# A change to a kernel

A Trainium2 kernel in raw Bass. Each change is traced through the code before it is run; then its result is given, and at the end why.

## The inputs

From the reference program:

~~~python
kernel_name = 'mk_xattn_seq_d4_seqx_r8_3a2d96'
~~~

The reference program's inputs, by name, type and shape:

~~~text
x: float32 [8, 100, 128]
ctx_1024: float32 [8, 1444, 128]
mask_Bx1xSxS2_bf0: bool [8, 1, 100, 1444]
L0_xattn_wq: float32 [128, 128]
L0_xattn_wk: float32 [128, 128]
L0_xattn_wv: float32 [128, 128]
L0_xattn_wo: float32 [128, 128]
L0_xattn_bo: float32 [128]
L0_xattn_gq: float32 [128]
L0_xattn_gkv: float32 [128]
L1_xattn_Wq: float32 [128, 128]
L1_xattn_bq: float32 [128]
L1_xattn_Wk: float32 [128, 128]
L1_xattn_bk: float32 [128]
L1_xattn_Wv: float32 [128, 128]
L1_xattn_bv: float32 [128]
L1_xattn_Wo: float32 [128, 128]
L1_xattn_bo: float32 [128]
L1_xattn_gamma: float32 [128]
L1_xattn_beta: float32 [128]
L2_xattn_Wq: float32 [128, 128]
L2_xattn_bq: float32 [128]
L2_xattn_Wk: float32 [128, 128]
L2_xattn_bk: float32 [128]
L2_xattn_Wv: float32 [128, 128]
L2_xattn_bv: float32 [128]
L2_xattn_W1: float32 [512, 128]
L2_xattn_b1: float32 [512]
L2_xattn_W2: float32 [128, 512]
L2_xattn_b2: float32 [128]
L2_xattn_ln_g: float32 [128]
L2_xattn_ln_b: float32 [128]
L3_xattn_Wq: float32 [128, 128]
L3_xattn_bq: float32 [128]
L3_xattn_Wk: float32 [128, 128]
L3_xattn_bk: float32 [128]
L3_xattn_Wv: float32 [128, 128]
L3_xattn_bv: float32 [128]
L3_xattn_ln_gamma: float32 [128]
L3_xattn_ln_beta: float32 [128]
~~~

## The kernel

This version passes the check below. Parts that the changes do not touch are left out, as marked.

~~~python
from contextlib import ExitStack
import numpy as np
import concourse.bass as bass
from concourse import mybir
F32 = mybir.dt.float32
F16 = mybir.dt.float16
BF16 = mybir.dt.bfloat16
U8 = mybir.dt.uint8
I32 = mybir.dt.int32
ALU = mybir.AluOpType
ACT = mybir.ActivationFunctionType
AX = mybir.AxisListType.X
B, S, D = 8, 100, 128
KEYS = 1444
H, DH = 16, 8
T, HT = 4, 4
QW = HT * S
FF = 512
NCH = 12
LONG = KEYS - (KEYS // NCH) * NCH
ROWS = [KEYS // NCH + (c < LONG) for c in range(NCH)]
COL = [sum(ROWS[:c]) for c in range(NCH + 1)]
SPANS = [(0, 4, ROWS[0]), (4, NCH, ROWS[4])]
GROUPS = [range(0, 4), range(4, 8), range(8, 12)]
SCALE = float(DH) ** -0.5
# ... lines 26 to 32 stand in the diff
TWO_ONES = float(np.ones(2, np.float16).view(np.float32)[0])
ROW = {n: i for i, n in enumerate(
    ["gq", "bo0", "bv1", "bo1", "g1", "b1", "bv2", "g2", "b2", "ff2", "bv3", "g3", "b3"])}
COLC = {n: i for i, n in enumerate(["gkv", "bk1", "bk2", "bk3", "bq2", "ffb0", "ffb1", "ffb2", "ffb3"])}
NG = [3, 3, 0, 3]
STEPS = [T * NCH, T * NCH, 0, T * NCH]
EPS = [1e-6, 1e-5, 1e-5, 1e-6]
NSTEP = NCH * T
AT = {"ct0": 0, "ct1": 3, "ct2": 6, "O": 7, "k0": 9, "OT": 11, "k1": 12, "wo": 14, "k2": 15, "xT": 17, "q": 19,
      "v0": 22, "v1": 24, "v2": 26, "mk0": 28, "mk1": 30, "mk2": 32, "mt0": 36, "mt1": 37, "mn": 41}
# ... lines 43 to 53 stand in the diff
ACC_AT = 3
class Unit:
    def __init__(self, layer, batch):
        self.L, self.batch = layer, batch
        self.par = batch % 2
        self.third = (B * (layer if layer < 2 else 2) + batch) % 3
    def rows_of(self, tile):
        return tile[:, self.batch, :]
def build(nc, ctx_in, x_in, mask_in, w_qkv, w_o, w_1, w_2, rows_in, cols_in, bq_in, headmask_in, heads_in, ident_in,
          causal_in, out):
    with ExitStack() as es:
        def sb(name, shape, dt=F32):
            return es.enter_context(nc.sbuf_tensor(name, shape, dt))
        def psum(name, banks=1):
            return es.enter_context(nc.psum_tensor(name, [128, 512 * banks], F32))
        wq = sb("wq", [128, 4, T, PARTS])
        wk = sb("wk", [128, 4, D])
        wv = sb("wv", [128, 4, D])
        wo = sb("wo", [128, 2, D])
        w1 = sb("w1", [128, FF])
        w2 = sb("w2", [128, FF // 128, D])
        wq16 = sb("wq16", [128, 2, 4, T, PARTS], F16)
        wk16 = sb("wk16", [128, 2, 4, D], F16)
        wv16 = sb("wv16", [128, 2, 4, D], F16)
        rows = sb("rows", [S, len(ROW), D])
        cols = sb("cols", [128, len(COLC)])
        bq = sb("bq", [PARTS, 4, T])
        bqs = sb("bqs", [PARTS, 4, T])
        headmask = sb("headmask", [PARTS, 3])
        headmask16 = sb("headmask16", [PARTS, 2], F16)
        ident = sb("ident", [128, 128])
        ident16 = sb("ident16", [128, 128], F16)
# ... lines 86 to 88 left out
        heads = sb("heads", [128, H])
        bq2 = sb("bq2", [128, 1])
# ... lines 91 to 94 left out
        maskflag = sb("maskflag", [1, 1], I32)
# ... lines 96 to 100 left out
        maskmax = sb("maskmax", [128, 2, NCH, S], BF16)
# ... lines 102 to 106 left out
        ctf = sb("ctf", [128, KEYS])
        ct = sb("ct", [128, 2, 2, KEYS], F16)
        kf = sb("kf", [128, KEYS])
        kp = sb("kp", [128, 2, KEYS], F16)
        krep = sb("krep", [PARTS, 2, T, KEYS], F16)
        vx = sb("vx", [128, 2, NCH * PAIRS, VW])
        xcur = sb("xcur", [S, D])
        xT = sb("xT", [128, 2, S], F16)
        qf = sb("qf", [PARTS, T, S])
        qs = sb("qs", [PARTS, T, S], F16)
        qx = sb("qx", [PARTS, 3, T, 2, S], F16)
        mx = sb("mx", [128, 2, T * QW], F16)
        mneg = sb("mneg", [S, H], F16)
        mrow = sb("mrow", [H, S], F16)
        probs = sb("probs", [128, PR, QW])
        osb = sb("osb", [128, QW])
        osum = sb("osum", [S, 2, H])
        oatt = sb("oatt", [S, 2, D])
        oT = sb("oT", [128, S])
# ... lines 126 to 133 left out
        cx2 = sb("cx2", [128, 2, S])
        k2 = sb("k2", [128, S])
        q2 = sb("q2", [128, S])
        v2 = sb("v2", [S, H, DH + 1])
        kbd2 = sb("kbd2", [128, H, S])
        sc2 = sb("sc2", [S, H, S])
        max2 = sb("max2", [S, H])
        pT2 = sb("pT2", [S, H, S])
        att2 = sb("att2", [S, D])
        aT2 = sb("aT2", [128, S])
        hT = sb("hT", [128, FF // 128, S])
        outsb = sb("outsb", [S, D])
        kept = nc.dram_tensor("kept", (2, 128, 2, KEYS), F16, kind="Internal").ap()
# ... lines 147 to 153 stand in the diff
            "ctx_loaded": [32, 32, 0, 32], "row_power": [1, 0, 0, 0], "ctx_normal": [1, 0, 0, 0],
            "ct_filled": G, "ct_read": G, "ct_lo": G, "k_filled": G, "k_read": G, "k_lo": G,
            "x_copied": one, "xT_filled": one, "x_hi": one, "x_lo": one, "q_filled": one, "q_read": one,
            "q_parts": one, "q_spread": one, "v_filled": G, "v_ready": G,
# ... lines 158 to 160 left out
            "m_ready": [2, 2, 0, 2], "mn_filled": one, "mrow_ready": one, "mrow_in": [32, 32, 0, 32],
            "sexp_ready": STEPS, "probs_ready": STEPS, "pv_done": STEPS,
            "acc_copied": one, "o_filled": one, "o_read": one, "o_normal": [0, 1, 0, 0], "oT_filled": no2,
            "oT_ready": no2, "wo_filled": no2, "wo_read": no2,
# ... lines 165 to 172 left out
        for name, per in {"nat2_in": 32, "cx2_filled": 1, "cx2_read": 1, "kqv2_filled": 1, "kqv2_read": 1,
                          "kbd2_ready": 1, "s2_filled": 4, "s2_read": 4, "max2_ready": 1, "less2_ready": 1,
                          "exp2_ready": 1, "pt2_filled": 4, "pt2_read": 4, "o2_filled": 1, "o2_read": 1,
                          "var2_ready": 1, "rstd2_ready": 1, "att2_ready": 1, "at2_filled": 1, "at2_read": 1,
                          "h2_filled": 1, "h2_read": 4, "w2_filled": 1, "w2_read": 1, "x2_next": 1, "own_2": 7}.items():
            PER[name] = [0, 0, per, 0]
        setup_names = ["const_in", "pool_ready", "ones_ready", "acc_zero", "wk_ready", "x_ready", "rest_ready", "x_power", "x_root", "setup",
                       "mask_in_all", "mask_counted", "flag_filled", "flag_ready"]
        sem = {name: es.enter_context(nc.semaphore(name)) for name in list(PER) + setup_names}
        READ = {"xT": ("x_lo", 1), "q": ("q_read", 1), "mn": ("mrow_ready", 1), "O": ("o_read", 1),
                "mt0": ("m_ready", 1), "mt1": ("m_ready", 2), "OT": ("oT_ready", 1), "wo": ("wo_read", 1), "cx2": ("cx2_read", 1), "kqv2": ("kqv2_read", 1),
                "o2": ("o2_read", 1), "at2": ("at2_read", 1), "h2": ("h2_read", 4), "w2": ("w2_read", 1)}
        for t in range(T):
            READ[f"s2{t}"] = ("s2_read", t + 1)
            READ[f"pt2{t}"] = ("pt2_read", t + 1)
        for g in range(3):
            READ[f"ct{g}"] = ("ct_read", g + 1)
            READ[f"k{g}"] = ("k_read", g + 1)
            READ[f"v{g}"] = ("v_ready", g + 1)
            READ[f"mk{g}"] = ("mask_ready", g + 1)
# ... lines 193 to 200 left out
        def max_tile(s, j):
            u, i = (s.top, j + LEAD) if j + LEAD < NSTEP else (s.prep, j + LEAD - NSTEP)
            return (u, i) if u is not None else None
        class Stage:
            def __init__(self, load=None, prep=None, top=None, exp=None, post=None):
                self.load, self.prep, self.top, self.exp, self.post = load, prep, top, exp, post
                self.att2, self.ff2 = [Unit(2, u.batch) if u is not None and u.L == 3 else None
# ... lines 208 to 211 left out
            return Stage(unit(n + 3), unit(n + 2), unit(n + 1), unit(n), unit(n - 1))
        def pipeline(units, run, first=-3, last=None):
            n = first
            last = len(units) if last is None else last
# ... lines 216 to 224 stand in the diff
                if use == "flag":
                    pe.wait_ge(sem["flag_ready"], 1)
                else:
                    pe.wait_ge(*at(READ[use][0], u, READ[use][1]))
# ... lines 229 to 233 left out
        def _(sp):
# ... lines 235 to 239 left out
            def load(u):
                src = batch_of(ctx_in, u)
# ... lines 242 to 244 left out
                sp.dma_start(nat[0:full, :, :], src[0:full * NCH * D].rearrange("(p c d) -> p c d", c=NCH, d=D)
                             ).then_inc(sem["ctx_loaded"], 16)
                sp.dma_start(nat[full:full + 1, 0:LONG, :], src[full * NCH * D:KEYS * D].rearrange("(b c d) -> b c d", b=1, d=D)
                             ).then_inc(sem["ctx_loaded"], 16)
            def load2(u):
                src = batch_of(ctx_in, u)
# ... lines 251 to 254 left out
                sp.dma_start(nat2[:, :], src[0:S * D].rearrange("(s d) -> s d", d=D)).then_inc(sem["nat2_in"], 16)
            def keep_keys(u, g):
                _, c0, n, _ = groups()[g]
                sp.wait_ge(*at("k_lo", u, g + 1))
                sp.wait_ge(*at(f"krep_in{g}", u, PER[f"krep_in{g}"][u.L] * -1))
                sp.dma_start(kept[u.par, :, :, c0:c0 + n], kp[:, :, c0:c0 + n]).then_inc(sem[f"k_kept{g}"], 16)
            def replicate(u, g, before, steps):
                _, c0, n, _ = groups()[g]
# ... lines 263 to 267 left out
                for i in range(2):
                    for j, part in enumerate((0, 0, 1)):
# ... lines 270 to 281 left out
            def maximum_row(u):
                sp.wait_ge(*at("mrow_ready", u, 1))
                for i in range(2):
                    at_row = STRIP * i + KROWS
                    sp.dma_start(qx[at_row:at_row + 1, u.third, :, :, :].rearrange("o t f s -> o (t f) s"),
                                 mrow[H // 2 * i:H // 2 * i + H // 2, :]).then_inc(sem["mrow_in"], 16)
            def store(u):
                dst = batch_of(out, u)
# ... lines 290 to 293 left out
            def stage(s, n):
# ... lines 295 to 300 left out
                if s.prep is not None and s.prep.L == 1:
                    src = batch_of(mask_in, s.prep)
# ... lines 303 to 318 left out
            def load_constants():
                for dst, src in ((ident[:, :], ident_in[0]), (xall[:, :, :], x_in.rearrange("b s d -> s b d")),
# ... lines 321 to 328 left out
                    sp.dma_start(dst, src).then_inc(sem["const_in"], 16)
# ... lines 330 to 338 left out
        def _(pool):
            def low_part(u, g, src, dst, reads, done):
                _, c0, n, _ = groups()[g]
# ... lines 342 to 357 left out
            def spread(u, before):
                if before is not None:
                    pool.wait_ge(*at("sexp_ready", before, NSTEP))
# ... lines 361 to 366 left out
            def squares(u):
                pool.wait_ge(*at("ctx_loaded", u, 32))
                for c0, c1, r in SPANS:
                    last = pool.tensor_tensor(sq[0:r, c0:c1, :], nat[0:r, c0:c1, :], nat[0:r, c0:c1, :], ALU.mult)
                last.then_inc(sem["squares_ready"], 1)
            def normalise(u):
                pool.wait_ge(*at("row_power", u, 1))
                for c0, c1, r in SPANS:
                    last = pool.tensor_tensor(rinv[0:r, c0:c1], ssq[0:r, c0:c1], half[0:r, c0:c1], ALU.pow)
                last.then_inc(sem["own_rinv"], 1)
                pool.wait_ge(*at("own_rinv", u, 1))
                for c0, c1, r in SPANS:
                    last = pool.tensor_tensor(nat[0:r, c0:c1, :], nat[0:r, c0:c1, :],
                                              rinv[0:r, c0:c1].unsqueeze(2).broadcast_to([r, c1 - c0, D]), ALU.mult)
                last.then_inc(sem["ctx_normal"], 1)
            def stage(s, n):
                if s.prep is not None:
                    for g in range(3):
                        low_part(s.prep, g, ctf, ct[:, s.prep.par], "ct_read", "ct_lo")
                if s.att2 is not None:
                    spread2(s.att2)
                if s.prep is not None:
                    for g in range(3):
                        low_part(s.prep, g, kf, kp, "k_read", "k_lo")
# ... lines 391 to 403 left out
            for i in range(2):
                pool.memset(vx[:, i, :, :], 0.0).then_inc(sem["pool_ready"], 1)
                pool.wait_ge(sem["pool_ready"], 2 + 2 * i)
                pool.memset(vx[:, i, :, :].rearrange("p a (f e) -> p a f e", f=2)[:, :, :, DH:DH + 1], 1.0
                            ).then_inc(sem["pool_ready"], 1)
                pool.wait_ge(sem["pool_ready"], 3 + 2 * i)
            pool.memset(v2[:, :, DH:DH + 1], 1.0).then_inc(sem["pool_ready"], 1)
            pool.wait_ge(sem["x_power"], 1)
            pool.tensor_tensor(rinvx[:, :], ssqx[:, :], half[0:S, 0:B], ALU.pow).then_inc(sem["x_root"], 1)
            pipeline(UNITS, stage, first=-2)
# ... lines 414 to 422 stand in the diff
                               at("ctx_loaded", u, PER["ctx_loaded"][u.L]))
                ps = begin(f"ct{g}", u)
                chunks, c0, _, r = groups()[g]
                for c in chunks:
                    to = chunk(c)[0] - c0
                    last = pe.transpose(ps[:, to:to + r], nat[0:r, c, :], ident[0:r, 0:r])
                last.then_inc(sem["ct_filled"], 1)
            def keys(u, g):
# ... lines 431 to 434 left out
                _, c0, n, _ = groups()[g]
                for j, (w, c) in enumerate(((0, 0), (0, 1), (1, 0))):
                    last = pe.matmul(ps[:, 0:n], wk16[:, w, u.L, :], ct[:, u.par, c, c0:c0 + n], start=(j == 0),
                                     stop=(j == 2))
                last.then_inc(sem["k_filled"], 1)
            def vals(u, g):
# ... lines 441 to 443 left out
                for i, c in enumerate(groups()[g][0]):
                    c0, r = chunk(c)
                    for j, (w, p) in enumerate(((0, 0), (1, 0), (0, 1))):
                        last = pe.matmul(ps[0:r, D * i:D * i + D], ct[:, u.par, p, c0:c0 + r], wv16[:, w, u.L, :],
                                         start=(j == 0), stop=(j == 2))
                last.then_inc(sem["v_filled"], 1)
            def mask(u, g):
                if g == 0:
                    pe.wait_ge(*at("mask_copied", u, 1))
                ps = begin(f"mk{g}", u)
# ... lines 454 to 457 left out
            def inputs(u):
                pe.wait_ge(*at("x_copied", u, 1))
                ps = begin("xT", u)
                pe.transpose(ps[:, 0:S], xcur[:, :], ident[0:S, 0:S]).then_inc(sem["xT_filled"], 1)
            def queries(u):
                pe.wait_ge(*at("x_lo", u, 1))
                ps = begin("q", u)
                for t in range(T):
                    for j, (w, p) in enumerate(((0, 0), (0, 1), (1, 0))):
                        last = pe.matmul(ps[0:PARTS, S * t:S * t + S], wq16[:, w, u.L, t, :], xT[:, p, :],
# ... lines 468 to 473 left out
            def max_product(u, j, a, masks):
                c, tp, i = tile_of(j)
                c0, r = chunk(c)
                if a == 0:
# ... lines 478 to 483 left out
                    pe.wait_ge(*at("smax_used", u, j - MR + 1))
# ... lines 485 to 493 left out
            def maxima(u, i):
                n = chunk(0)[1]
                pe.wait_ge(*at("smax_used", u, NSTEP))
# ... lines 497 to 508 left out
            def exp_product(u, j, a, masks):
                c, tp, i = tile_of(j)
                c0, r = chunk(c)
                if a == 0:
# ... lines 513 to 516 left out
                    pe.wait_ge(*at("probs_ready", u, j - SR + 1))
# ... lines 518 to 526 left out
                    last.then_inc(sem["sexp_ready"], 1)
            def values(u, j):
# ... lines 529 to 535 left out
                if VALUES_AT[j] >= NSTEP and j % TOGETHER == 0:
                    pe.wait_ge(*at("probs_ready", u, j + TOGETHER))
                for a in range(2):
                    q = 2 * a + i
                    last = pe.matmul(acc[32 * q:32 * q + VW, 2 * S * tp:2 * S * tp + 2 * S],
                                     vx[0:r, u.par, PAIRS * c + 2 * (2 * tp + a) + i, :],
                                     probs[0:r, j % PR, 2 * S * a:2 * S * a + 2 * S],
                                     start=(c == 0 and tp == 0), stop=(c == NCH - 1), skip_group_check=True)
                last.then_inc(sem["pv_done"], 1)
            def output(u):
                pe.wait_ge(*at("acc_copied", u, 1))
                ps = begin("O", u)
# ... lines 548 to 550 left out
            def output_back(u):
                pe.wait_ge(*at("o_normal" if u.L else "o_read", u, 1))
                ps = begin("OT", u)
                pe.transpose(ps[:, 0:S], oatt[:, 0, :], ident[0:S, 0:S]).then_inc(sem["oT_filled"], 1)
            def project(u):
                pe.wait_ge(*at("oT_ready", u, 1))
                ps = begin("wo", u)
                pe.matmul(ps[0:S, 0:D], oT[:, :], wo[:, u.L, :], start=True, stop=True).then_inc(sem["wo_filled"], 1)
            def context_input2(u):
                pe.wait_ge(*at("nat2_in", u, 32))
                ps = begin("cx2", u)
                pe.transpose(ps[:, 0:S], nat2[:, :], ident[0:S, 0:S])
                pe.transpose(ps[:, S:2 * S], x2[:, :], ident[0:S, 0:S]).then_inc(sem["cx2_filled"], 1)
            def keys_queries_values2(u):
                pe.wait_ge(*at("cx2_read", u, 1))
                ps = begin("kqv2", u)
                pe.matmul(ps[:, 0:S], wk[:, 2, :], cx2[:, 0, :], start=True, stop=True)
                for t in range(T):
                    pe.matmul(ps[32 * t:32 * t + 32, S:2 * S], wq[:, 2, t, 0:32], cx2[:, 1, :], start=True, stop=True)
                pe.matmul(ps[0:S, 2 * S:2 * S + D], cx2[:, 0, :], wv[:, 2, :], start=True, stop=True
                          ).then_inc(sem["kqv2_filled"], 1)
            def scores2(u, t):
                if t == 0:
                    pe.wait_ge(*at("kbd2_ready", u, 1))
                ps = begin(f"s2{t}", u)
                pe.matmul(ps[0:S, 0:QW], q2[:, :], kbd2[:, HT * t:HT * t + HT, :].rearrange("p h s -> p (h s)"),
                          start=True, stop=True).then_inc(sem["s2_filled"], 1)
            def transposed2(u, t):
                if t == 0:
                    pe.wait_ge(*at("exp2_ready", u, 1))
                ps = begin(f"pt2{t}", u)
                for h in range(HT):
                    last = pe.transpose(ps[0:S, S * h:S * h + S], sc2[:, HT * t + h, :], ident[0:S, 0:S])
                last.then_inc(sem["pt2_filled"], 1)
            def values2(u, t):
# ... lines 586 to 592 stand in the diff
                if t == T - 1:
                    last.then_inc(sem["o2_filled"], 1)
            def attention_back2(u):
                pe.wait_ge(*at("att2_ready", u, 1))
                ps = begin("at2", u)
                pe.transpose(ps[:, 0:S], att2[:, :], ident[0:S, 0:S]).then_inc(sem["at2_filled"], 1)
            def hidden2(u):
                pe.wait_ge(*at("at2_read", u, 1))
                ps = begin("h2", u)
                for j in range(FF // 128):
                    last = pe.matmul(ps[:, S * j:S * j + S], w1[:, 128 * j:128 * j + 128], aT2[:, :], start=True, stop=True)
                last.then_inc(sem["h2_filled"], 1)
            def feed_forward2(u):
                pe.wait_ge(*at("h2_read", u, FF // 128))
                ps = begin("w2", u)
                for j in range(FF // 128):
                    last = pe.matmul(ps[0:S, 0:D], hT[:, j, :], w2[:, j, :], start=(j == 0), stop=(j == FF // 128 - 1))
                last.then_inc(sem["w2_filled"], 1)
            def layer2(s, j):
# ... lines 612 to 624 left out
                if s.ff2 is not None:
                    if j == AT2_FF["at"]:
                        attention_back2(s.ff2)
                    if j == AT2_FF["h"]:
                        hidden2(s.ff2)
                    if j == AT2_FF["w2"]:
                        feed_forward2(s.ff2)
            def flag_sum():
                pe.wait_ge(sem["mask_counted"], 1)
                ps = begin("flag", None)
                pe.matmul(ps[0:1, 0:1], maskcount[:, :], ones[:, :], start=True, stop=True
                          ).then_inc(sem["flag_filled"], 1)
            def stage(s, n, masks=False):
                for j in range(NSTEP):
# ... lines 639 to 644 left out
                    for i in range(NSTEP):
                        if VALUES_AT[i] == NSTEP + j and s.post is not None:
                            values(s.post, i)
                    for i in range(NSTEP):
                        if VALUES_AT[i] == j and s.exp is not None:
                            values(s.exp, i)
                    for g in range(3):
                        if s.prep is not None and j == AT[f"ct{g}"]:
# ... lines 653 to 655 left out
                        if s.prep is not None and s.prep.L == 1 and j == AT[f"mk{g}"]:
# ... lines 657 to 659 left out
                    if s.post is not None and j == AT["O"]:
                        output(s.post)
                    if s.post is not None and s.post.L < 3 and j == AT["OT"]:
                        output_back(s.post)
                    if s.post is not None and s.post.L < 3 and j == AT["wo"]:
                        project(s.post)
                    if s.prep is not None and j == AT["xT"]:
# ... lines 667 to 669 left out
                    for i in range(2):
                        if s.top is not None and j == AT[f"mt{i}"]:
                            maxima(s.top, i)
                    if s.top is not None and j == AT["mn"]:
                        maximum_rows(s.top)
                    layer2(s, j)
                    if n == FLAG_STAGE and j == NSTEP - 1:
# ... lines 677 to 679 left out
            flag = pe.value_load(maskflag[0:1, 0:1])
            before = list(held)
            with pe.If(flag != 0):
                pipeline(UNITS, lambda s, n: stage(s, n, masks=True), *MASK_STAGES)
            held[:] = before
# ... lines 685 to 691 stand in the diff
                _, c0, n, _ = groups()[g]
                if part == 0:
# ... lines 694 to 700 stand in the diff
            def keys(u, g, part):
                _, c0, n, _ = groups()[g]
                if part == 0:
                    if g == 0:
# ... lines 705 to 711 stand in the diff
                    op.then_inc(sem["k_read"], 1)
            def vals(u, g):
                chunks, _, _, r = groups()[g]
                if u is UNITS[0]:
                    act.wait_ge(sem["pool_ready"], 6)
# ... lines 717 to 723 stand in the diff
                act.copy(maskb[:, :], mask8[:, :]).then_inc(sem["mask_copied"], 1)
# ... lines 725 to 731 stand in the diff
                    act.wait_ge(sem["x_ready"], 1)
                if u.L:
                    act.wait_ge(*(at("x_next", Unit(0, u.batch), 1) if u.L == 1 else
                                  at("x2_next", Unit(2, u.batch), 1)))
                act.copy(xcur[:, :], u.rows_of(xall)
# ... lines 737 to 747 stand in the diff
                act.wait_ge(*at("sexp_ready", u, j + 1))
                act.activation(probs[0:r, j % PR, :], sexp[j % SR][0:r, 0:QW], ACT.Exp).then_inc(sem["probs_ready"], 1)
            def accumulated(u):
                act.wait_ge(*at("pv_done", u, STEPS[u.L]))
# ... lines 752 to 769 stand in the diff
                        act.activation(sc2[:, :, :], sc2[:, :, :], ACT.Exp).then_inc(sem["exp2_ready"], 1)
# ... lines 771 to 788 stand in the diff
                    if s.exp is not None:
                        exps(s.exp, j)
                    if s.post is not None and j == ACC_AT:
                        accumulated(s.post)
                    for g in range(3):
                        for part in range(2):
                            if s.prep is not None and j == AT[f"ct{g}"] + part:
                                context(s.prep, g, part)
                            if s.prep is not None and j == AT[f"k{g}"] + part:
                                keys(s.prep, g, part)
                        if s.prep is not None and s.prep.L == 1 and j == AT[f"mk{g}"]:
# ... lines 800 to 802 left out
                    if s.post is not None and s.post.L < 3 and j == AT["OT"]:
                        output_back(s.post)
                    if s.prep is not None and j == AT["xT"] - 3:
                        input_copy(s.prep)
                    if s.prep is not None and j == AT["xT"]:
                        inputs(s.prep)
                    if s.prep is not None and s.prep.L == 1 and j == AT["mk0"] - 3:
                        mask_bytes(s.prep)
                    layer2(s, j)
                    if n == FLAG_STAGE - 1 and j == AT["v2"] + 1:
                        act.wait_ge(sem["mask_in_all"], 16)
                        act.activation(anymask[:, :], anymask[:, :], ACT.Copy, accum_out=maskcount[:, :]
                                       ).then_inc(sem["mask_counted"], 1)
                    if s.top is not None and j == AT["mn"]:
# ... lines 817 to 823 stand in the diff
        def _(dve):
            counted = {}
            def own(name, u, op):
# ... lines 827 to 830 left out
            def power(u, part):
                if part == 0:
                    dve.wait_ge(*at("squares_ready", u, 1))
                c0, c1, r = SPANS[part]
                op = dve.tensor_reduce(ssq[0:r, c0:c1], sq[0:r, c0:c1, :], AX, ALU.add)
                if part == 1:
                    own("own_power", u, op)
                    for c0, c1, r in SPANS:
                        op = dve.tensor_scalar(ssq[0:r, c0:c1], ssq[0:r, c0:c1], 1.0 / D, EPS[0], ALU.mult, ALU.add)
# ... lines 840 to 849 stand in the diff
                dve.wait_ge(*at("q_spread", u, 0))
                own("own_q", u, dve.tensor_copy(qs[:, :, :], qf[:, :, :]))
                dve.scalar_tensor_tensor(out=qs[:, :, :], in0=qs[:, :, :], scalar=headmask[:, 2:3], in1=qf[:, :, :],
                                         op0=ALU.mult, op1=ALU.add).then_inc(sem["q_parts"], 1)
            def maximum(u, i):
# ... lines 855 to 857 left out
                src, dst = smax[i % MR][0:r, 0:QW], mx[0:r, u.par, QW * t:QW * t + QW]
                if c == 0:
                    op = dve.tensor_copy(dst, src)
                else:
                    op = dve.tensor_tensor(dst, src, dst, ALU.max)
# ... lines 863 to 869 stand in the diff
                own(own_name, u, dve.tensor_reduce(mv[:, k, 0:1], src, AX, ALU.add))
                own(own_name, u, dve.scalar_tensor_tensor(out=xn[:, k, :], in0=mv[:, k, 0:1].broadcast_to([S, D]),
                                                          scalar=-1.0 / D, in1=src, op0=ALU.mult, op1=ALU.add))
                own(own_name, u, dve.tensor_tensor_reduce(squared[:, k, :], xn[:, k, :], xn[:, k, :], 1.0, 0.0, ALU.mult,
                                                          ALU.add, mv[:, k, 1:2]))
                dve.tensor_scalar(vare[:, k:k + 1], mv[:, k, 1:2], 1.0 / D, EPS[u.L], ALU.mult, ALU.add
                                  ).then_inc(sem[done], 1)
            def scale(u, dst, done):
                k, own_name, ready = (1, "own_2", "rstd2_ready") if u.L == 2 else (0, "own_ln", "rstd_ready")
                dve.wait_ge(*at(ready, u, 1))
                own(own_name, u, dve.scalar_tensor_tensor(out=xn[:, k, :], in0=xn[:, k, :], scalar=rstd[:, k:k + 1],
                                                          in1=rows[:, ROW[f"g{u.L}"], :], op0=ALU.mult, op1=ALU.mult))
                dve.tensor_tensor(dst, xn[:, k, :], rows[:, ROW[f"b{u.L}"], :], ALU.add).then_inc(sem[done], 1)
            def residual(u):
# ... lines 884 to 890 stand in the diff
                    op = dve.reciprocal(sums[:, f], o[:, f, :, :, (DH + 1) * f + DH])
                own("own_o", u, op)
                for f in range(2):
                    op = dve.tensor_tensor(to[:, f], o[:, f, :, :, (DH + 1) * f:(DH + 1) * f + DH],
                                           sums[:, f].unsqueeze(3).broadcast_to([S, 2, 4, DH]), ALU.mult)
# ... lines 896 to 899 left out
                bv = rows[:, ROW[f"bv{u.L}"], :]
                if u.L == 1:
                    dve.tensor_tensor(oatt[:, 0, :], oatt[:, 0, :], bv, ALU.add).then_inc(sem["o_normal"], 1)
                    return
                own("own_o", u, dve.tensor_tensor(y[:, 0, :], oatt[:, 0, :], bv, ALU.add))
                own("own_o", u, dve.tensor_tensor(y[:, 0, :], y[:, 0, :], residual(u), ALU.add))
# ... lines 906 to 912 stand in the diff
                    dve.tensor_tensor(residual(u), y[:, 0, :], residual(u), ALU.add).then_inc(sem["x_next"], 1)
                    return
                own("own_y", u, dve.tensor_tensor(y[:, 0, :], y[:, 0, :], residual(u), ALU.add))
# ... lines 916 to 926 stand in the diff
                dve.wait_ge(*at("o2_read", u, 1))
                own("own_2", u, dve.tensor_tensor(y[:, 1, :], oatt[:, 1, :], rows[:, ROW["bv2"], :], ALU.add))
                own("own_2", u, dve.tensor_tensor(y[:, 1, :], y[:, 1, :], residual(u), ALU.add))
# ... lines 930 to 936 stand in the diff
            def layer2(s, j):
                if s.att2 is not None:
                    for t in range(T):
                        if j == AT2[f"s{t}"]:
                            causal2(s.att2, t)
                    if j == AT2["max"]:
                        dve.wait_ge(*at("s2_read", s.att2, T))
                        dve.tensor_reduce(max2[:, :], sc2[:, :, :], AX, ALU.max, negate=True).then_inc(sem["max2_ready"], 1)
                    if j == AT2["o"] + 1:
                        output2(s.att2)
                    if j == AT2["scale"]:
                        scale(s.att2, att2[:, :], "att2_ready")
                if s.ff2 is not None and j == AT2_FF["w2"] + 1:
                    feed_forward2(s.ff2)
            def stage(s, n):
                counted.clear()
                for j in range(NSTEP):
# ... lines 954 to 956 left out
                    if s.post is not None and j == AT["O"] + 1:
                        output(s.post)
                    if s.post is not None and s.post.L < 3 and j == AT["wo"] + 1:
                        projected(s.post)
                    if s.prep is not None and j == AT["xT"]:
# ... lines 962 to 964 left out
                    if s.post is not None and s.post.L == 1 and j == AT["q"] + 3:
                        scale(s.post, residual(s.post), "x_next")
                    if s.post is not None and s.post.L == 3 and j == AT["q"] + 3:
                        dve.wait_ge(*at("out_sent", s.post, 0))
                        scale(s.post, outsb[:, :], "out_ready")
                    for part in range(2):
                        if s.load is not None and s.load.L == 0 and j == AT["v2"] + 3 + 3 * part:
                            power(s.load, part)
                    for i in range(2):
                        if s.top is not None and j == AT[f"mt{i}"]:
# ... lines 975 to 994 left out
            dve.tensor_scalar(ssqx[:, :], ssqx[:, :], 1.0 / D, EPS[0], ALU.mult, ALU.add).then_inc(sem["x_power"], 1)
# ... lines 996 to 1008 left out
            dve.tensor_scalar(bq2[:, :], cols[:, COLC["bq2"]:COLC["bq2"] + 1], SCALE, None, ALU.mult)
            dve.memset(ones[:, :], 1.0).then_inc(sem["rest_ready"], 1)
            pipeline(UNITS, stage, first=-2)
def kernel(**inputs):
# ... lines 1013 to 1028 left out
    rows = np.stack([a[row[n]] for n in ROW])
    b1 = a["L2_xattn_b1"].reshape(FF // 128, 128)
    cols = np.stack([a["L0_xattn_gkv"], a["L1_xattn_bk"], a["L2_xattn_bk"], a["L3_xattn_bk"], a["L2_xattn_bq"],
# ... lines 1032 to 1057 left out
~~~

## The check

Each version is built for the chip and then run in the instruction-level simulator with its race detector on. The run must end, and the outputs must be finite and agree with the reference within bounds. A version can fail by a data race, a semaphore race, a deadlock, NaN or inf, wrong values, a read of memory that it has not written, or a refusal by the build. The simulator fills memory that was never written with NaN and refuses most reads of bytes that still belong to an earlier tile.

## Change 1, to the kernel above

~~~diff
--- before.py
+++ after.py
@@ -26,7 +26,7 @@
 MASKED = [-30000.0, -1e30]
 VW = 2 * (DH + 1)
 PAIRS = H // 2
-PR, SR, MR = 10, 2, 3
+PR, SR, MR = 10, 3, 3
 PARTS = 128
 STRIP = 64
 KROWS = 48
@@ -43,11 +43,6 @@
 AT2 = {"cx": 4, "kqv": 10, "s0": 16, "s1": 18, "s2": 20, "s3": 21, "max": 22, "exp": 28, "pt0": 30, "pt1": 32,
        "pt2": 34, "pt3": 36, "o": 40, "scale": 45}
 AT2_FF = {"at": 1, "h": 8, "w2": 13}
-BANK = {"ct0": 0, "ct1": 1, "ct2": 0, "O": 1, "k0": 0, "OT": 1, "k1": 0, "wo": 1, "k2": 0, "xT": 1, "q": 0, "v0": 1,
-        "v1": 0, "v2": 1, "mk0": 0, "mk1": 1, "mk2": 0, "mt0": 1, "mt1": 0, "mn": 1, "flag": 1}
-BANK3 = {"ct0": 0, "at2": 1, "ct1": 0, "cx2": 1, "ct2": 0, "O": 1, "h2": 0, "k0": 1, "kqv2": 0, "k1": 1, "w2": 0, "k2": 1,
-         "s20": 0, "xT": 1, "s21": 0, "q": 1, "s22": 0, "s23": 1, "v0": 0, "v1": 1, "v2": 0, "pt20": 1, "pt21": 0,
-         "pt22": 1, "pt23": 0, "mt0": 1, "mt1": 0, "o2": 1, "mn": 0}
 TOGETHER = 4
 VALUES_AT = [j // TOGETHER * TOGETHER + TOGETHER + 1 for j in range(NSTEP)]
 LEAD = 13
@@ -147,7 +142,7 @@
         smax = [psum(f"smax{i}") for i in range(MR)]
         sexp = [psum(f"sexp{i}") for i in range(SR)]
         acc = psum("acc")
-        shared = [psum(f"shared{i}") for i in range(2)]
+        shared = psum("shared")
         G = NG
         one, no2 = [1, 1, 0, 1], [1, 1, 0, 0]
         PER = {
@@ -216,9 +211,7 @@
             while n <= last:
                 run(stage_of(n, units), n)
                 n += 1
-        def bank(use, u):
-            return BANK3[use] if u is not None and u.L >= 2 else BANK[use]
-        held = [None, None]
+        held = [None]
         def await_read(pe, i):
             if held[i] is not None:
                 use, u = held[i]
@@ -414,9 +407,9 @@
         @block.tensor
         def _(pe):
             def begin(use, u):
-                await_read(pe, bank(use, u))
-                held[bank(use, u)] = (use, u)
-                return shared[bank(use, u)]
+                await_read(pe, 0)
+                held[0] = (use, u)
+                return shared
             def context(u, g):
                 if g == 0:
                     pe.wait_ge(*at("ctx_normal", u, 1) if u.L == 0 else
@@ -586,7 +579,7 @@
                 if t == 0:
                     pe.wait_ge(*at("pt2_read", u, T))
                     begin("o2", u)
-                ps = shared[bank("o2", u)]
+                ps = shared
                 for h in range(HT * t, HT * t + HT):
                     last = pe.matmul(ps[0:S, (DH + 1) * h:(DH + 1) * h + DH + 1], pT2[:, h, :], v2[:, h, :], start=True,
                                      stop=True)
@@ -685,7 +678,7 @@
             with pe.Else():
                 pipeline(UNITS, stage, *MASK_STAGES)
             pipeline(UNITS, stage, first=MASK_STAGES[1] + 1)
-            held[:] = [None, None]
+            held[:] = [None]
         @block.scalar
         def _(act):
             def context(u, g, part):
@@ -694,7 +687,7 @@
                     act.wait_ge(*at("ct_filled", u, g + 1))
                     if g == 0:
                         act.wait_ge(*at("ct_lo", u, 0))
-                dst, src = (ctf[:, c0:c0 + n], ct[:, u.par, 0, c0:c0 + n])[part], shared[bank(f"ct{g}", u)][:, 0:n]
+                dst, src = (ctf[:, c0:c0 + n], ct[:, u.par, 0, c0:c0 + n])[part], shared[:, 0:n]
                 op = act.copy(dst, src) if u.L else act.mul(dst, src, cols[:, COLC["gkv"]:COLC["gkv"] + 1])
                 if part == 1:
                     op.then_inc(sem["ct_read"], 1)
@@ -705,7 +698,7 @@
                         for i in range(3):
                             act.wait_ge(*at(f"k_kept{i}", u, 0))
                     act.wait_ge(*at("k_filled", u, g + 1))
-                dst, src = (kf[:, c0:c0 + n], kp[:, 0, c0:c0 + n])[part], shared[bank(f"k{g}", u)][:, 0:n]
+                dst, src = (kf[:, c0:c0 + n], kp[:, 0, c0:c0 + n])[part], shared[:, 0:n]
                 bk = COLC[f"bk{u.L}"] if u.L else 0
                 op = act.activation(dst, src, ACT.Identity, bias=cols[:, bk:bk + 1]) if u.L else act.copy(dst, src)
                 if part == 1:
@@ -717,7 +710,7 @@
                 act.wait_ge(*at("v_filled", u, g + 1))
                 a0, a1 = PAIRS * chunks[0], PAIRS * (chunks[-1] + 1)
                 act.copy(vx[0:r, u.par, a0:a1, :].rearrange("p a (f e) -> p a f e", f=2)[:, :, :, 0:DH],
-                         shared[bank(f"v{g}", u)][0:r, 0:2 * DH * (a1 - a0)].rearrange("p (a f d) -> p a f d", f=2, d=DH)
+                         shared[0:r, 0:2 * DH * (a1 - a0)].rearrange("p (a f d) -> p a f d", f=2, d=DH)
                          ).then_inc(sem["v_ready"], 1)
             def mask_bytes(u):
                 act.wait_ge(*at("mask_loaded", u, 16))
@@ -725,7 +718,7 @@
             def mask(u, g):
                 c0, r = GROUPS[g][0], ROWS[GROUPS[g][0]]
                 act.wait_ge(*at("mk_filled", u, g + 1))
-                act.copy(maskmax[0:r, u.par, c0:c0 + 4, :], shared[bank(f"mk{g}", u)][0:r, :].bitcast(BF16)[:, 0:4 * S].rearrange(
+                act.copy(maskmax[0:r, u.par, c0:c0 + 4, :], shared[0:r, :].bitcast(BF16)[:, 0:4 * S].rearrange(
                     "p (c s) -> p c s", c=4)).then_inc(sem["mask_ready"], 1)
             def input_copy(u):
                 if u is UNITS[0]:
@@ -737,11 +730,11 @@
                          ).then_inc(sem["x_copied"], 1)
             def inputs(u):
                 act.wait_ge(*at("xT_filled", u, 1))
-                act.copy(xT[:, 0, :], shared[bank("xT", u)][:, 0:S]).then_inc(sem["x_hi"], 1)
+                act.copy(xT[:, 0, :], shared[:, 0:S]).then_inc(sem["x_hi"], 1)
             def maximum_rows(u):
                 act.wait_ge(*at("mn_filled", u, 1))
                 act.wait_ge(*at("mrow_in", u, 0))
-                act.copy(mrow[:, :], shared[bank("mn", u)][0:H, :].bitcast(F16)[:, 0:S]).then_inc(sem["mrow_ready"], 1)
+                act.copy(mrow[:, :], shared[0:H, :].bitcast(F16)[:, 0:S]).then_inc(sem["mrow_ready"], 1)
             def exps(u, j):
                 r = chunk(j // T)[1]
                 act.wait_ge(*at("pv_done", u, j - PR + 1))
@@ -752,18 +745,18 @@
                 act.copy(osb[:, :], acc[:, 0:QW]).then_inc(sem["acc_copied"], 1)
             def output_back(u):
                 act.wait_ge(*at("oT_filled", u, 1))
-                act.copy(oT[:, :], shared[bank("OT", u)][:, 0:S]).then_inc(sem["oT_ready"], 1)
+                act.copy(oT[:, :], shared[:, 0:S]).then_inc(sem["oT_ready"], 1)
             def layer2(s, j):
                 u = s.att2
                 if u is not None:
                     if j == AT2["cx"]:
                         act.wait_ge(*at("cx2_filled", u, 1))
-                        act.copy(cx2[:, :, :].rearrange("p a s -> p (a s)"), shared[bank("cx2", u)][:, 0:2 * S]).then_inc(sem["cx2_read"], 1)
+                        act.copy(cx2[:, :, :].rearrange("p a s -> p (a s)"), shared[:, 0:2 * S]).then_inc(sem["cx2_read"], 1)
                     if j == AT2["kqv"]:
                         act.wait_ge(*at("kqv2_filled", u, 1))
-                        act.activation(k2[:, :], shared[bank("kqv2", u)][:, 0:S], ACT.Identity, bias=cols[:, COLC["bk2"]:COLC["bk2"] + 1])
-                        act.activation(q2[:, :], shared[bank("kqv2", u)][:, S:2 * S], ACT.Identity, bias=bq2[:, :], scale=SCALE)
-                        act.copy(v2[:, :, 0:DH], shared[bank("kqv2", u)][0:S, 2 * S:2 * S + D].rearrange("s (h d) -> s h d", d=DH)
+                        act.activation(k2[:, :], shared[:, 0:S], ACT.Identity, bias=cols[:, COLC["bk2"]:COLC["bk2"] + 1])
+                        act.activation(q2[:, :], shared[:, S:2 * S], ACT.Identity, bias=bq2[:, :], scale=SCALE)
+                        act.copy(v2[:, :, 0:DH], shared[0:S, 2 * S:2 * S + D].rearrange("s (h d) -> s h d", d=DH)
                                  ).then_inc(sem["kqv2_read"], 1)
                     if j == AT2["exp"]:
                         act.wait_ge(*at("less2_ready", u, 1))
@@ -771,18 +764,18 @@
                     for t in range(T):
                         if j == AT2[f"pt{t}"]:
                             act.wait_ge(*at("pt2_filled", u, t + 1))
-                            act.copy(pT2[:, HT * t:HT * t + HT, :].rearrange("p h s -> p (h s)"), shared[bank(f"pt2{t}", u)][0:S, 0:QW]
+                            act.copy(pT2[:, HT * t:HT * t + HT, :].rearrange("p h s -> p (h s)"), shared[0:S, 0:QW]
                                      ).then_inc(sem["pt2_read"], 1)
                 u = s.ff2
                 if u is not None:
                     if j == AT2_FF["at"]:
                         act.wait_ge(*at("at2_filled", u, 1))
-                        act.copy(aT2[:, :], shared[bank("at2", u)][:, 0:S]).then_inc(sem["at2_read"], 1)
+                        act.copy(aT2[:, :], shared[:, 0:S]).then_inc(sem["at2_read"], 1)
                     if j == AT2_FF["h"]:
                         act.wait_ge(*at("h2_filled", u, 1))
                         for i in range(FF // 128):
                             k = COLC["ffb0"] + i
-                            act.activation(hT[:, i, :], shared[bank("h2", u)][:, S * i:S * i + S], ACT.Gelu, bias=cols[:, k:k + 1]
+                            act.activation(hT[:, i, :], shared[:, S * i:S * i + S], ACT.Gelu, bias=cols[:, k:k + 1]
                                            ).then_inc(sem["h2_read"], 1)
             def stage(s, n):
                 for j in range(NSTEP):
@@ -817,7 +810,7 @@
                         maximum_rows(s.top)
                     if n == FLAG_STAGE and j == NSTEP - 1:
                         act.wait_ge(sem["flag_filled"], 1)
-                        act.copy(maskflag[:, :], shared[BANK["flag"]][0:1, 0:1]).then_inc(sem["flag_ready"], 1)
+                        act.copy(maskflag[:, :], shared[0:1, 0:1]).then_inc(sem["flag_ready"], 1)
             act.wait_ge(sem["const_in"], 16 * 14)
             pipeline(UNITS, stage)
         @block.vector
@@ -840,10 +833,10 @@
                     op.then_inc(sem["row_power"], 1)
             def inputs(u):
                 dve.wait_ge(*at("x_hi", u, 1))
-                dve.tensor_tensor(xT[:, 1, :], shared[bank("xT", u)][:, 0:S], xT[:, 0, :], ALU.subtract).then_inc(sem["x_lo"], 1)
+                dve.tensor_tensor(xT[:, 1, :], shared[:, 0:S], xT[:, 0, :], ALU.subtract).then_inc(sem["x_lo"], 1)
             def queries(u):
                 dve.wait_ge(*at("q_filled", u, 1))
-                dve.scalar_tensor_tensor(out=qf[:, :, :], in0=shared[bank("q", u)][0:PARTS, 0:T * S].rearrange("p (t s) -> p t s", t=T),
+                dve.scalar_tensor_tensor(out=qf[:, :, :], in0=shared[0:PARTS, 0:T * S].rearrange("p (t s) -> p t s", t=T),
                                          scalar=SCALE, in1=bqs[:, u.L, :].unsqueeze(2).broadcast_to([PARTS, T, S]),
                                          op0=ALU.mult, op1=ALU.add).then_inc(sem["q_read"], 1)
                 dve.wait_ge(*at("q_read", u, 1))
@@ -863,7 +856,7 @@
                 op.then_inc(sem["smax_used"], 1)
             def maxima(u, i):
                 dve.wait_ge(*at("mt_filled", u, i + 1))
-                dve.tensor_reduce(mneg[:, 8 * i:8 * i + 8], shared[bank(f"mt{i}", u)][0:S, :].bitcast(F16).rearrange(
+                dve.tensor_reduce(mneg[:, 8 * i:8 * i + 8], shared[0:S, :].bitcast(F16).rearrange(
                     "s (h n) -> s h n", h=8)[:, :, 0:chunk(0)[1]], AX, ALU.max, negate=True).then_inc(sem["m_ready"], 1)
             def centre(u, src):
                 k, own_name, done = (1, "own_2", "var2_ready") if u.L == 2 else (0, "own_ln", "var_ready")
@@ -884,7 +877,7 @@
                 return u.rows_of(xall)
             def output(u):
                 dve.wait_ge(*at("o_filled", u, 1))
-                o = shared[bank("O", u)][0:S, :].rearrange("s (a f q v) -> s f a q v", a=2, f=2, q=4)
+                o = shared[0:S, :].rearrange("s (a f q v) -> s f a q v", a=2, f=2, q=4)
                 sums = osum[:, 0, :].rearrange("s (a q f) -> s f a q", a=2, q=4)
                 to = oatt[:, 0, :].rearrange("s (a q f d) -> s f a q d", a=2, q=4, f=2)
                 for f in range(2):
@@ -906,7 +899,7 @@
                 centre(u, y[:, 0, :])
             def projected(u):
                 dve.wait_ge(*at("wo_filled", u, 1))
-                dve.tensor_tensor(y[:, 0, :], shared[bank("wo", u)][0:S, 0:D], rows[:, ROW[f"bo{u.L}"], :], ALU.add
+                dve.tensor_tensor(y[:, 0, :], shared[0:S, 0:D], rows[:, ROW[f"bo{u.L}"], :], ALU.add
                                   ).then_inc(sem["wo_read"], 1)
                 dve.wait_ge(*at("wo_read", u, 1))
                 if u.L == 0:
@@ -916,11 +909,11 @@
                 centre(u, y[:, 0, :])
             def causal2(u, t):
                 dve.wait_ge(*at("s2_filled", u, t + 1))
-                dve.tensor_tensor(sc2[:, HT * t:HT * t + HT, :], shared[bank(f"s2{t}", u)][0:S, 0:QW].rearrange("p (h s) -> p h s", h=HT),
+                dve.tensor_tensor(sc2[:, HT * t:HT * t + HT, :], shared[0:S, 0:QW].rearrange("p (h s) -> p h s", h=HT),
                                   causal[:, :].unsqueeze(1).broadcast_to([S, HT, S]), ALU.add).then_inc(sem["s2_read"], 1)
             def output2(u):
                 dve.wait_ge(*at("o2_filled", u, 1))
-                o = shared[bank("o2", u)][0:S, 0:(DH + 1) * H].rearrange("s (h e) -> s h e", h=H)
+                o = shared[0:S, 0:(DH + 1) * H].rearrange("s (h e) -> s h e", h=H)
                 own("own_2", u, dve.reciprocal(osum[:, 1, :].unsqueeze(2), o[:, :, DH:DH + 1]))
                 dve.tensor_tensor(oatt[:, 1, :].rearrange("s (h d) -> s h d", h=H), o[:, :, 0:DH],
                                   osum[:, 1, :].unsqueeze(2).broadcast_to([S, H, DH]), ALU.mult).then_inc(sem["o2_read"], 1)
@@ -930,7 +923,7 @@
                 centre(u, y[:, 1, :])
             def feed_forward2(u):
                 dve.wait_ge(*at("w2_filled", u, 1))
-                dve.tensor_tensor(y[:, 1, :], shared[bank("w2", u)][0:S, 0:D], rows[:, ROW["ff2"], :], ALU.add
+                dve.tensor_tensor(y[:, 1, :], shared[0:S, 0:D], rows[:, ROW["ff2"], :], ALU.add
                                   ).then_inc(sem["w2_read"], 1)
                 dve.wait_ge(*at("w2_read", u, 1))
                 dve.tensor_tensor(residual(u), y[:, 1, :], att2[:, :], ALU.add).then_inc(sem["x2_next"], 1)
~~~

### Trace

1. Hunks in order.
 - SR goes from 2 to 3: the number of `sexp` banks, the index `j % SR`, and the waits that contain SR.
 - BANK and BANK3 go.
 - `shared` goes from two PSUM tensors to one.
 - `bank()` goes and `held` shrinks to one entry.
 - `begin` always waits on and returns the single bank, and `values2` uses it.
 - `held[:] = [None]` at the end.
 - Every ACT and DVE read of `shared[bank(..)]` becomes `shared[..]`, with partition and column ranges unchanged: ct, k, v, mk, xT, mn, OT, cx2, kqv2, pt2, at2, h2, flag, q, mt, O, wo, s2, o2, w2.

2. PSUM space. `smax` 3 + `sexp` 3 + `acc` 1 + `shared` 1 = 8 banks of 2 KiB, and 8 exist. Before the change it was 3+2+1+2 = 8. It fits exactly.

3. Indexing. `shared` is now a `[128, 512]` F32 tensor, so `shared[0:S, :].bitcast(F16)` has 1024 columns, or 8 x 128 in `maxima`. The widest context use is n = 4 x 121 = 484 columns. All ranges stay in the bank.

4. Is a tenant of the single bank overwritten before it is read? `begin` calls `await_read(pe, 0)`, which waits on `READ[use]` of the last holder. For xT this is `x_lo`, which DVE raises after waiting for ACT's `x_hi`, so both readers are covered. For h2 it is `h2_read` 4, for mt0 and mt1 `m_ready` 1 and 2, for kqv2 the increment on ACT's last of three reads. `values2` begins at t == 0 and then keeps the bank. `before = list(held)` restores a list of one for the Else branch. Overwrites are closed by `await_read`.

5. Can the single bank deadlock? Every new wait must point to a reader whose own waits lie earlier in the PE stream.
 - PE step 7, "O", now waits for ct2's `ct_read`. ACT raises it in step 7, after `exps(.., 7)`, which needs `sexp_ready` 8. The products belong at the head of PE's step body; their call lines are left out.
 - Step 9, k0, waits for `o_read` from DVE step 8.
 - Step 15, k2, waits for `wo_read` from DVE step 15, which needs `wo_filled` of PE step 14.
 - Step 37, mt1, waits for `m_ready` 1 from DVE step 36.

6. The layer 2 mix.
 - Step 1, at2, waits for ct0's read in ACT step 1.
 - Step 4, cx2, waits for ct1's second part, also in ACT step 4 and ahead of ACT's `layer2`.
 - Step 8, h2, waits for `o_read` of DVE step 8.
 - Step 13, w2, waits for k1's part 1 in ACT step 13.
 - Step 36 runs mt0 and then pt23, which waits for `m_ready` 1.
 - Step 41, mn, waits for `o2_read` of DVE step 41, which needs `o2_filled` of the `values2` calls. The step of those calls is left out, but DVE reads at `AT2["o"] + 1`.
 No cycle shows in the printed lines.

7. Write after read on `sexp` with three slots. `exp_product` has `pe.wait_ge(*at("probs_ready", u, j - SR + 1))`. At j = 3 it waits for 1, so the exp of tile 0 (slot 0) is done. At j = 20 it waits for 18, tile 17, slot 2, the same slot as 20. At j = 0 of the next unit it waits for base - 2, so tile 45 of the previous unit is done; 48 % 3 = 0, so slot 0 matches. This overwrite is ordered.

8. What else did that wait provide? `values(u, j)` reads `probs[0:r, j % PR, ..]`, which ACT writes in `exps` with an increment of `probs_ready`. The printed wait of `values` is `if VALUES_AT[j] >= NSTEP and j % TOGETHER == 0: pe.wait_ge(*at("probs_ready", u, j + TOGETHER))`. VALUES_AT is `j // 4 * 4 + 5`: tiles 0..3 give 5, tiles 20..23 give 25, tiles 40..43 give 45, and tiles 44..47 give 49. Only the last group meets the condition. For the eleven others the only printed `probs_ready` wait is the one in `exp_product`.

9. Numbers before the change, SR = 2. By step 5 PE has run `exp_product(5)`, waiting for 5 - 2 + 1 = 4, so tiles 0..3 are in `probs` before `values(0..3)`. At step 25 it waits for 24, covering 20..23. At step 45 it waits for 44, covering 40..43. The cover is exact, with no slack.

10. Numbers after, SR = 3. At step 5 PE waits for 3, so only tiles 0, 1, 2 are done. `values(3)` reads `probs` slot 3, which needs `probs_ready` 4. At step 25 the wait is 23, and tile 23 in slot 3 is uncovered. At step 45 it is 43, and tile 43 is uncovered. The last tile of each in-stage group has lost its order.

11. Could another wait give it? In the stage body `values` precedes every `begin` of the same step. The `begin` calls of steps 3 and 4 wait for earlier tenants: at step 4 cx2 waits for ct1's read in ACT step 4, after ACT issued `exps(4)`, but that exists only for layer 3 units. In the first stages with `s.exp`, ct1 at step 3 waits for ct0's read in ACT step 1, which says nothing of tile 3. ct2 comes only at step 6. The `pv_done` wait is on ACT's side and points the other way. Lines 529 to 535 at the head of `values` are left out; the printed condition reads as the case `exp_product` does not cover.

12. `probs` slots. `exps` waits for `pv_done` at j - 9. 48 % 10 is 8, so slot reuse across units leans on PE order through `sexp_ready`: tile 4 of a unit follows the `values` of step 1. SR does not enter there.

13. Weighing. The single bank itself looks sound. The deeper `sexp` ring weakens the wait that also ordered ACT's write of `probs` before PE's read: tile 3 at step 5 is read with only three exps guaranteed. No printed line closes it, and a race detector should report this unordered write and read pair before any value is compared. The forecast is a data race on `probs`.

Verdict before the run: it fails with a data race (chance of passing: 12 in 100).

### Result

The version failed with a data race.

~~~text
RaceCondition: Single-core race (core 0)
READ(probs) without proper synchronization with prior op WRITE(probs) which is Activation instruction #39, but this READ is only synchronized with Activation instructions through #38.
Prior Instruction I-21073 : ACT Activation wait:S[sexp_ready]>=4 out=[dt.float32@probs_set+1200:[[4000, 121], [1, 400]]] in=[dt.float32@sexp0_set:[[512, 121], [1, 400]], 0, 1, 0] func=ActivationFunctionType.Exp  update:S[probs_ready]++1
Current Instruction I-2099 :  PE Matmult out=[dt.float32@acc_set+16584:[[512, 18], [1, 200]]] in=[dt.float32@probs_set+1200:[[4000, 121], [1, 200]], dt.float32@vx_set+90:[[3456, 121], [1, 18]]] start_tensor_calc=False stop_tensor_calc=False tile_size=(128, 32) tile_position=(0, 32) 
~~~

## Trying a fix

Steps 8 to 10 found this: I-21073, ACT with `sexp_ready` >= 4, writes tile 3 at `probs_set+1200`; PE's I-2099 reads it ordered only through Activation #38, not #39. With SR = 3, `values` needs its own wait per group, leaving the deeper ring intact.

~~~diff
--- before.py
+++ after.py
@@ -527,5 +527,5 @@
                     pe.wait_ge(*at("v_ready", u, NG[u.L]))
                     pe.wait_ge(*at("acc_copied", u, 0))
-                if VALUES_AT[j] >= NSTEP and j % TOGETHER == 0:
+                if j % TOGETHER == 0:
                     pe.wait_ge(*at("probs_ready", u, j + TOGETHER))
                 for a in range(2):
~~~

Each group of four now waits for `probs_ready` j + 4 before its first read, so tiles 3, 23 and 43 are covered. At step 5 the count is 4, which SR = 2 already demanded there, so this wait adds no cycle that the passing version lacked. PSUM stays at 8 banks. The remaining risk is the single shared bank: a left-out call order could still deadlock or expose a second race, though the printed steps show neither. Chance of passing: 84 in 100.

The patched version passed the check.

The pass confirms that one wait per group orders each read of `probs` on the executed path, and that the single shared bank and three `sexp` slots hold with it there; the patched version was not run on a chip. The patch cures the fault. It keeps both parts of the change. At the eleven in-stage group steps PE again waits, in `values`, for the count that SR = 2 gave; the slot wait of `exp_product` keeps the looser count of the third slot.

## Why change 1 failed

The rule comes from the code: before `values` reads tile j of `probs`, PE must be ordered after `exps(.., j)`, as by a wait for `probs_ready` of at least j + 1. Before the change the slot wait in `exp_product`, with `j - SR + 1` at SR = 2, supplied this for the eleven in-stage groups.

A chip could be harmed: the architecture page of the Trainium skill calls unsynchronised access by independent engines a real hazard, and PE could read old or partly written `probs`.

The trace in hindsight. The forecast was right, and by the real cause. Steps 8 to 10 decided it, and step 10 named the very tile, slot and count.

One sentence is too broad: step 10 ends by saying that the last tile of each in-stage group has lost its order. By step 5, PE's "O" at step 7 waits for ct2's `ct_read`, which ACT raises after `exps(.., 7)`, so where a stage has both `s.post` and `s.prep` tile 7 is still ordered before its `values` at step 9. In the same way k1 at step 12 waits for `oT_ready`, raised after `exps(.., 11)`, and orders tile 11 where `s.post.L < 3`. Tile 3, on which the verdict rests, has such a cover where cx2 runs at step 4, as step 11 says; the reported tile 3, of the first unit, has none.

Steps 9 to 11 rested on left-out lines at the head of `values`; the message settles that nothing there orders tile 3 of the first unit. Step 5 took the place of the product calls from unseen lines, and step 12 leans on the same order. The single shared bank, judged sound in steps 4 to 6, is kept by the patched version, so its pass supports that judgement in the simulator.

To carry over. When a ring's depth changes, list every read that relies on the ring's slot wait for its data as well, and recompute that wait's count at the step where the last tile of each group is consumed.
